# A change to a kernel

A Trainium2 kernel in raw Bass. Each change is traced through the code before it is run; then its result is given, and at the end why.

## The inputs

From the reference program:

~~~python
kernel_name = 'mk_gps_d1_gnn_r8_08c565'
~~~

The reference program's inputs, by name, type and shape:

~~~text
x: float32 [6250, 256]
src: int32 [100000]
dst: int32 [100000]
edge_attr_64: float32 [100000, 64]
node_vec1: float32 [6250, 1]
L0_gnn_W_self: float32 [256, 256]
L0_gnn_W_func: float32 [256, 256]
L0_gnn_W_att: float32 [1, 576]
L0_mix_Wq: float32 [256, 256]
L0_mix_bq: float32 [256]
L0_mix_Wk: float32 [256, 256]
L0_mix_bk: float32 [256]
L0_mix_Wv: float32 [256, 256]
L0_mix_bv: float32 [256]
L0_mix_Wo: float32 [256, 256]
L0_mix_bo: float32 [256]
L0_mix_W1: float32 [256, 1024]
L0_mix_b1: float32 [1024]
L0_mix_W2: float32 [1024, 256]
L0_mix_b2: float32 [256]
L0_mix_ln1_g: float32 [256]
L0_mix_ln1_b: float32 [256]
L0_mix_ln2_g: float32 [256]
L0_mix_ln2_b: float32 [256]
L0_ffn_router_w1: float32 [256, 128]
L0_ffn_router_b1: float32 [128]
L0_ffn_router_w2: float32 [128, 6]
L0_ffn_router_b2: float32 [6]
L0_ffn_expert_w1: float32 [6, 256, 256]
L0_ffn_expert_b1: float32 [6, 256]
L0_ffn_expert_w2: float32 [6, 256, 256]
L0_ffn_expert_b2: float32 [6, 256]
L0_ffn_expert_w3: float32 [6, 256, 256]
L0_ffn_expert_b3: float32 [6, 256]
~~~

## The kernel

This version passes the check below. Parts that the changes do not touch are left out, as marked.

~~~python
from contextlib import ExitStack
import concourse.bass as bass
from concourse import mybir
F32 = mybir.dt.float32
I32 = mybir.dt.int32
U32 = mybir.dt.uint32
BF16 = mybir.dt.bfloat16
F32R = mybir.dt.float32r
ALU = mybir.AluOpType
ACT = mybir.ActivationFunctionType
AX = mybir.AxisListType
N, D = 6250, 256
# ... lines 13 to 15 left out
GROUPS = N // GROUP
# ... lines 17 to 19 left out
STEPS = 850
# ... lines 21 to 23 left out
RUN = 17
RUNS = STEPS // RUN
RING = 3 * RUN
ROW = D + 2
# ... lines 28 to 35 stand in the diff
         for by, at, first in (("dve", BY_DVE, 1), ("pe", BY_PE, -1))}
FF = 1024
FC = FF // 128
# ... lines 39 to 41 left out
ZS = STEPS // GROUPS
# ... lines 43 to 53 left out
PRODUCTS = [("blocks", 0, 0), ("blocks", 0, 1)] + [(kind, g, j) for i in range(1, GROUPS + 1) for kind, g, j in
# ... lines 55 to 57 left out
READ_BY = {"func": "scored", "kv": "p1_phi", "index": "a_done", "blocks": "spread"}
# ... lines 59 to 67 left out
T = 128
# ... lines 69 to 82 left out
class Own:
    def __init__(self, eng, sem, per, group):
        self.eng, self.sem, self.per, self.group, self.k = eng, sem, per, group, 0
    def did(self, ins):
        ins.then_inc(self.sem, 1)
        self.k += 1
    def settle(self):
        self.eng.wait_ge(self.sem, self.group * self.per + self.k)
    def end(self):
        assert self.k == self.per, (self.k, self.per)
def freed(eng, sem, count):
    if not (isinstance(count, int) and count <= 0):
        eng.wait_ge(sem, count)
def repeated(eng, n, body, first=0, peeled=1):
    for i in range(first, first + peeled):
        body(i)
    with eng.Fori(first + peeled, n) as i:
        body(i)
def build(nc, x, src, dst, attr, wselfT, wfuncT, wfunc, att_nodes, att_edge, wq, wk, wv, wo, w1, w2,
# ... lines 102 to 104 left out
    with ctx:
        def sb(name, shape, dt=F32, stack=ctx):
            return stack.enter_context(nc.sbuf_tensor(name, shape, dt))
        sems = {}
        def s(name):
            if name not in sems:
                sems[name] = ctx.enter_context(nc.semaphore(name))
            return sems[name]
# ... lines 113 to 138 left out
        iota_p = sb("iota_p", [128, 1])
# ... lines 140 to 182 left out
        before = sb("before", [TABLES, 1])
# ... lines 184 to 235 left out
        st2, mv2 = sb("st2", [R, 2, 6]), sb("mv2", [R, 2, 2])
# ... lines 237 to 274 left out
        rel_oh = sb("rel_oh", [128, RUN * R + 3], BF16, stack=place)
# ... lines 276 to 294 left out
        def pt(b):
# ... lines 296 to 316 left out
        def scored(k, what):
            return ORDER["dve" if what in BY_DVE else "pe"][k, what] if k >= 0 else 0
        def runs_at(n):
            return [(k, n + LEAD - RUN * k) for k in range(max(0, (n + LEAD) // RUN - 1), min(RUNS, (n + LEAD) // RUN + 1))]
# ... lines 321 to 324 left out
        def _(sp):
# ... lines 326 to 406 left out
            def relative_in(k):
                freed(sp, s("k_pe"), scored(k - 1, "s2"))
                load("rel_in", rel_oh[:, 0:RUN * R], rel_d[RUN * k:RUN * (k + 1)].rearrange("t e -> (t e)")[None, :].to_broadcast([128, RUN * R]))
            def run_in(k):
                h = k % 2
                freed(sp, s("k_dve"), scored(k - 2, "p"))
# ... lines 413 to 424 left out
            def mix_in(g):
                freed(sp, s("l_self_ps"), g)
                load("m_xnT", xnT_in.rearrange("p c n -> p (c n)"),
                     xnT_d[bass.ds(g, 1)].rearrange("g p n -> (g p) n"))
                freed(sp, s("m_xb"), g)
                load_rows("m_xn", xn_in, rows_of(xn_rows, g))
            def self_out(g):
                sp.wait_ge(s("l_self"), g + 1)
                load_rows("self_out", rows_of(self_rows, g), l_self)
            def mix_out(g):
                sp.wait_ge(s("m_out"), g + 1)
                load_rows("m_stored", rows_of(mix_rows, g), m_o)
            def whole_in(g):
                freed(sp, s("m_out"), g)
                load_rows("m_whole", m_x, rows_of(x, g))
                load_rows("m_whole", m_xr, rows_of(xn_rows, g))
            fill_v = [t.rearrange("(g a p) d -> g p a d", a=FILLS[p], p=128) for p, t in enumerate(sorted_d)]
            mix_in(0)
            sp.wait_ge(s("ew_in"), 16 * CS)
            load("ews_out", ews_d.rearrange("(q c) e -> q (c e)", c=CS), ew_l)
            sp.wait_ge(s("ews_out"), 16)
            run_in(0)
# ... lines 447 to 466 stand in the diff
                    for p, n in enumerate(FILLS):
                        load("filled", fill_v[p][bass.ds(i, 1)].rearrange("g p a d -> (g p) a d"),
# ... lines 469 to 485 left out
            mix_out(GROUPS - 1)
# ... lines 487 to 523 left out
        def _(pool):
            own = Own(pool, s("pool_own"), 0, 0)
            iota = dict(allow_small_or_imprecise_dtypes=True)
# ... lines 527 to 549 left out
            pool.iota(iota_p[:], [[0, 1]], base=0, channel_multiplier=1, **iota).then_inc(s("consts"), 1)
# ... lines 551 to 598 left out
        def _(pe):
# ... lines 600 to 619 left out
            def bank_read(kind, g, j):
                n = SLOT[kind, g, j] - len(ROTATION)
                if n >= 0:
                    was, g0, j0 = PRODUCTS[n]
                    pe.wait_ge(s(READ_BY[was]), g0 + 1 if was == "index" else 2 * g0 + j0 + 1)
            def transposes(g):
                pe.wait_ge(s("normed"), g + 1)
                freed(pe, s("columns"), g)
                for c in range(2):
                    for j in range(2):
                        last = pe.transpose(pt(2)[:, c, j * R:(j + 1) * R], n_x[g % LN][:, j, c * 128:(c + 1) * 128],
# ... lines 631 to 664 left out
            for i in range(GROUPS + 3):
# ... lines 666 to 674 left out
                if i == GROUPS + 2:
                    pe.wait_ge(s("scored"), 2 * GROUPS)
# ... lines 677 to 698 left out
            def queries(g):
                pe.wait_ge(s("m_xnT"), 16 * (g + 1))
                freed(pe, s("l_self"), g)
                for o in range(2):
                    for c in range(2):
                        last = mm(pt(0)[:, o, :], wq_s[:, c, o * 128:(o + 1) * 128], xnT_in[:, c, :], c == 0, c == 1)
                last.then_inc(s("m_q"), 1)
            def self_part(g):
                pe.wait_ge(s("m_qread"), 2 * (g + 1))
                pe.wait_ge(s("m_min"), 2 * (g + 1))
                for j in range(2):
                    for c in range(2):
                        last = mm(pr_(0)[:, j, :], xnT_in[:, c, j * R:(j + 1) * R], wself_s[:, c, :], c == 0, c == 1)
                last.then_inc(s("l_self_ps"), 1)
            def attention(g):
                pe.wait_ge(s("m_phi"), g + 1)
                freed(pe, s("m_yT"), g)
                for o in range(2):
                    last = mm(pt(1)[:, o, :], ksbd[:, o, :], m_n[:, o, :], True, True)
                last.then_inc(s("m_nd"), 1)
            def project(g):
                pe.wait_ge(s("m_att"), g + 1)
                for j in range(2):
                    for c in range(2):
                        last = mm(pr_(1)[:, j, :], m_e[:, c, j * R:(j + 1) * R], wo_s[:, c, :], c == 0, c == 1)
                last.then_inc(s("m_o_ps"), 1)
            def turn(g):
                pe.wait_ge(s("m_y"), g + 1)
                for c in range(2):
                    for j in range(2):
                        last = pe.transpose(pt(1)[:, c, j * R:(j + 1) * R], m_y[:, j, c * 128:(c + 1) * 128],
                                            ident[0:R, 0:R])
                last.then_inc(s("m_T"), 1)
            def hidden(g, f):
                pe.wait_ge(s("m_yT"), g + 1)
                freed(pe, s("m_hread"), g * 8 + f - 1)
                for c in range(2):
                    last = mm(bank[5 + f % 2][:, 0:GROUP], w1_s[:, c, f * 128:(f + 1) * 128], m_yT[:, c, :], c == 0, c == 1)
                last.then_inc(s("m_h"), 1)
            def down(g, j, h):
                if h == 0:
                    pe.wait_ge(s("m_hread"), g * 8 + 8)
                if j == 0 and h == 0:
                    freed(pe, s("m_z2"), g)
                for f in range(h * FC // 2, (h + 1) * FC // 2):
                    last = mm(pr_(7)[:, j, :], m_h[:, f, j * R:(j + 1) * R], w2_s[:, f, :], f == 0, f == FC - 1)
# ... lines 745 to 751 stand in the diff
                last.then_inc(s("k_pe"), 1)
            def turn_scores(k):
                pe.wait_ge(s("k_dve"), scored(k, "u1"))
                pe.transpose(k_turn, k_u[:], ident[0:R, 0:R]).then_inc(s("k_pe"), 1)
            def ends(k):
                pe.wait_ge(s("k_dve"), scored(k, "sb"))
                mm(k_ends[:, 0:RUN], k_b[:, 0:1], ident[0:RUN, 0:RUN], True, True)
                mm(k_ends[:, RUN:2 * RUN], k_b[:, R - 1:R], ident[0:RUN, 0:RUN], True, True).then_inc(s("k_pe"), 1)
            def carried(k):
                pe.wait_ge(s("k_dve"), scored(k, "row"))
                mm(k_col, k_rows[0:1, 0, :], ones_row[:, 0:1], True, True)
                mm(k_moved, ones_row[:, 0:R], k_rows[0:1, 2, :], True, True).then_inc(s("k_pe"), 1)
            def turn_back(k):
                pe.wait_ge(s("k_dve"), scored(k, "p"))
                pe.transpose(k_far, k_e[:], ident[0:RUN, 0:RUN]).then_inc(s("k_pe"), 1)
            def scores(n):
                for k, at in reversed(runs_at(n)):
                    for what, do in (("s2", look_up), ("ut", turn_scores), ("fl", ends), ("col", carried), ("pt", turn_back)):
# ... lines 770 to 817 stand in the diff
            pe.wait_ge(s("kvbd"), 4)
            for c in range(2):
                last = pe.transpose(bank[7][:, c * 128:(c + 1) * 128], kvbd[:, c, :], ident[:])
            last.then_inc(s("kv_done"), 1)
            attention(0)
# ... lines 823 to 825 left out
            last.then_inc(s("kv_done"), 1)
            pe.wait_ge(s("wself"), 2)
            pe.wait_ge(s("kvbd"), 6)
# ... lines 829 to 838 stand in the diff
                pe.wait_ge(s(f"group_in{k}"), 32 * GIN[k] + 96 * (g // CBUF + 1))
                to = pr_(2 + 2 * (g % 2))
                mm(to, ident[0:R, 0:R], c_xn[k], True, False)
                pe.wait_ge(s("c_have"), 2 * g + 2)
                mm(to, ident[0:R, 0:R], c_self[k], False, True).then_inc(s("c_gnn"), 1)
            def norm_turn(g):
                pe.wait_ge(s("normed"), GROUPS + 2 * (g + 1))
                freed(pe, s("c_xT"), g)
                for c in range(2):
                    for j in range(2):
                        last = pe.transpose(pt(1)[:, c, j * R:(j + 1) * R],
# ... lines 850 to 945 left out
        def _(act):
# ... lines 947 to 952 left out
            def n_rstd(g):
                m, l, r = (mv, lnv, rstd) if g % 2 == 0 else (mv2, lnv2, rstd2)
# ... lines 955 to 959 left out
            def n_columns(g):
# ... lines 961 to 963 left out
                act.activation(n_xT[g % XB], pt(2), ACT.Copy).then_inc(s("columns"), 1)
            def func_copy(g, j):
# ... lines 966 to 971 left out
                act.activation(sc[:, 2 * g + j:2 * g + j + 1], of[0:R, D + 1:D + 2], ACT.Copy).then_inc(s("scored"), 1)
# ... lines 973 to 1009 left out
            def m_queries(g):
                act.wait_ge(s("m_min"), 2 * (g + 1))
                freed(act, s("m_o_ps"), g)
                act.activation(m_e, m_q, ACT.Exp).then_inc(s("m_exp"), 1)
                freed(act, s("m_phi"), g)
                for o in range(2):
                    act.activation(m_r[:, o], pt(0)[:, o], ACT.Relu, bias=bq_c[:, o:o + 1]).then_inc(s("m_qread"), 1)
            def m_norm(g):
                ln_rstd(GROUPS + g, "var", "ln", "rstd", mv, lnv, rstd)
            def m_turn(g):
                act.wait_ge(s("m_T"), g + 1)
                freed(act, s("m_h"), g * 8)
                act.activation(m_yT, pt(1), ACT.Copy).then_inc(s("m_yT"), 1)
            def m_hidden(g, f):
                act.wait_ge(s("m_h"), g * 8 + f + 1)
                freed(act, s("m_d"), 2 * g)
                act.activation(m_h[:, f], bank[5 + f % 2][:, 0:GROUP], ACT.Relu, bias=b1_c[:, f:f + 1]).then_inc(s("m_hread"), 1)
            def m_norm2(g):
                ln_rstd(g, "m_var2", "m_ln2", "m_rstd2", mv2, lnv2, rstd2)
# ... lines 1029 to 1032 left out
            def shares(n):
                k, z = divmod(n, RUN)
                if z == 0:
                    act.wait_ge(s("k_dve"), scored(k, "ap"))
# ... lines 1037 to 1039 left out
            def rescale(k):
                act.wait_ge(s("k_dve"), scored(k, "cm"))
# ... lines 1042 to 1053 left out
            def selections(i, z0, z1):
                for z in range(z0, z1):
                    select(i * ZS + z)
# ... lines 1057 to 1079 stand in the diff
                freed(act, s("self_out"), 32 * i)
                act.activation(l_self, pr_(0), ACT.Copy).then_inc(s("l_self"), 1)
            act.wait_ge(s("w2_in"), 16 * LOADS_MIX)
            m_queries(0)
            self_copy(0)
            def clear(a, b):
                return act.activation(acc[:, a:b], zeros[0:R, 0:1].to_broadcast([R, b - a]), ACT.Copy).then_inc(s("cleared"), 1)
            m_norm(0)
            act.wait_ge(s("kv_done"), 1)
            act.wait_ge(s("ew_out"), 16)
            act.wait_ge(s("tables_out"), 48)
            clear(LROW + 4, BLOCKS * (D + 1) // 2)
            m_turn(0)
# ... lines 1093 to 1102 stand in the diff
                act.wait_ge(s(f"group_in{k}"), 32 * GIN[k] + 96 * (g // CBUF + 1))
                for j in range(2):
                    act.activation(c_self[k][:, j], c_self[k][:, j], ACT.Copy,
# ... lines 1106 to 1112 left out
            def norm_copy(g):
                act.wait_ge(s("c_T1"), g + 1)
                freed(act, s("c_rh_ps"), g - 1)
                act.activation(c_xT[g % 2], pt(1), ACT.Copy).then_inc(s("c_xT"), 1)
# ... lines 1117 to 1186 left out
        def _(v):
            t = Own(v, s("tab_own"), 0, 0)
            def p1_statistics(g):
                own = Own(v, s("p1a_own"), 2, g)
                v.wait_ge(s(f"group_in{g % LN}"), 32 * (g // LN + 1))
                st_, mv_ = (st, mv) if g % 2 == 0 else (st2, mv2)
# ... lines 1193 to 1198 left out
                own.end()
            def p1_norm(g):
                v.wait_ge(s("var"), 2 * g + 2)
                v.wait_ge(s("rstd"), g + 1)
                m, r = (mv, rstd) if g % 2 == 0 else (mv2, rstd2)
# ... lines 1204 to 1250 left out
            for c in range(CS):
                ins = v.tensor_scalar(blocks_oh[:, c, :], iota_h[0:QS, :], tabs[:, 3, c:c + 1], None, ALU.is_equal)
# ... lines 1253 to 1302 left out
            def carry_gates():
                v.wait_ge(s("pre_in"), 32)
                first, end, lst, rel, end0, lst0 = (gates[:, k, :] for k in range(TABLES + 2))
                run_on, carry, where = (gates[:, TABLES + 2 + k, :] for k in range(3))
                t.did(v.tensor_tensor(carry, first, end0, ALU.is_equal))
# ... lines 1308 to 1310 left out
                t.did(v.tensor_tensor(first, first, end, ALU.is_equal))
# ... lines 1312 to 1318 left out
            def pack_blocks():
# ... lines 1320 to 1323 left out
                each = blk_f.rearrange("p (g z) -> p g z", z=ZS)
# ... lines 1325 to 1329 left out
                n = ZS - 3 * PACK
                t.did(v.scalar_tensor_tensor(to[:, :, 0:n], each[:, :, 3 * PACK:ZS], 262144.0, to[:, :, 0:n], ALU.mult, ALU.add))
# ... lines 1332 to 1342 left out
            v.memset(rel_oh[:, RUN * R:], 0.0).then_inc(s("v_ones"), 1)
# ... lines 1344 to 1366 left out
            def parts(whole, part, sem):
                for k in range(PART):
                    v.tensor_copy(part(k), whole(0)).then_inc(s(sem), 1)
                    if k < PART - 1:
                        v.wait_ge(s(sem), k + 1)
                        t.did(v.tensor_copy(whole(1), part(k)))
# ... lines 1373 to 1397 left out
            def blocks_of(i):
                _, values = nc.values_load_multi_w_load_instructions(
                    blk_pk[:, bass.ds(i * PACK, PACK)], engines=[mybir.EngineType.DVE], min_val=0, max_val=(1 << 24) - 1,
                    skip_runtime_bounds_check_because="four numbers below 64 each, packed by pack_blocks")
                return [((values[z % PACK] >> (6 * (z // PACK))) & 63).with_bounds(min_val=0, max_val=BLOCKS - 1) for z in range(ZS)]
            def spread_of(own, z, st_, j):
                own.did(v.bn_stats(st_[:, j, :], z[:, j, :]))
            def mean_var(own, st_, mv_, sem):
                own.settle()
                apart(v, "past")
                for j in range(2):
                    v.bn_aggr(mv_[:, j, :], st_[:, j, :]).then_inc(s(sem), 1)
# ... lines 1410 to 1413 left out
            def m_clip(g):
                v.wait_ge(s("m_q"), g + 1)
                freed(v, s("m_exp"), g)
                for o in range(2):
                    v.tensor_scalar(m_q[:, o], pt(0)[:, o], bq_c[:, o:o + 1], 0.0, ALU.add,
                                    ALU.min).then_inc(s("m_min"), 1)
            def m_sum(g):
                v.wait_ge(s("m_exp"), g + 1)
                v.wait_ge(s("m_qread"), 2 * g + 2)
                freed(v, s("m_nd"), g)
                v.tensor_tensor(m_n, m_e, m_r, ALU.add).then_inc(s("m_phi"), 1)
            def m_den(g):
                own = Own(v, s("ma_own"), 3, g)
                v.wait_ge(s("m_nd"), g + 1)
                own.did(v.tensor_scalar(m_q, pt(1), 1e-6, None, ALU.add))
                return own
# ... lines 1430 to 1433 left out
            def m_quotient(own, g):
                own.settle()
                own.end()
                freed(v, s("m_o_ps"), g)
                v.tensor_tensor(m_e, m_n, m_q, ALU.mult).then_inc(s("m_att"), 1)
            def m_attention(g):
                own = m_den(g)
                m_inverse(own, 0)
                m_inverse(own, 1)
                m_quotient(own, g)
            def m_biased(g):
                v.wait_ge(s("m_xn"), 32 * (g + 1))
                freed(v, s("m_T"), g)
                by_row(xn_in, m_z, 0, ALU.add).then_inc(s("m_xb"), 1)
            def m_residual(g):
                v.wait_ge(s("m_xb"), g + 1)
                v.wait_ge(s("m_o_ps"), g + 1)
                v.tensor_tensor(m_z, pr_(1), m_z, ALU.add).then_inc(s("m_z"), 1)
            def m_spread(g, own, j):
                v.wait_ge(s("m_z"), g + 1)
                spread_of(own, m_z, st, j)
            def m_scaled(g, own, j):
                v.wait_ge(s("rstd"), GROUPS + g + 1)
                scaled(own, m_z, mv, rstd, j)
# ... lines 1458 to 1460 left out
            def m_normed(own):
                own.settle()
                own.end()
                by_row(m_z, m_y, 2, ALU.add).then_inc(s("m_y"), 1)
            def m_affine(g):
                own = Own(v, s("mb_own"), 5, g)
                m_spread(g, own, 0)
                m_spread(g, own, 1)
                mean_var(own, st, mv, "var")
                m_scaled(g, own, 0)
                m_scaled(g, own, 1)
                m_gained(own)
                m_normed(own)
            def m_keep(g):
                v.wait_ge(s("m_y"), g + 1)
                freed(v, s("m_z2"), g)
                by_row(m_y, m_yb, 3, ALU.add).then_inc(s("m_yb"), 1)
            def m_down(g):
                v.wait_ge(s("m_d"), 2 * (g + 1))
                v.wait_ge(s("m_yb"), g + 1)
                freed(v, s("m_affine"), g)
                v.tensor_tensor(m_z2, pr_(7), m_yb, ALU.add).then_inc(s("m_z2"), 1)
            def m_spread2(g, own, j):
                v.wait_ge(s("m_z2"), g + 1)
                spread_of(own, m_z2, st2, j)
            def m_scaled2(g, own, j):
                v.wait_ge(s("m_rstd2"), g + 1)
                scaled(own, m_z2, mv2, rstd2, j)
            def m_gained2(own):
                own.settle()
                own.did(by_row(m_z2, m_z2, 4, ALU.mult))
            def m_normed2(g, own):
                own.settle()
                v.wait_ge(s("m_stored"), 32 * (g + 1))
                by_row(m_z2, m_o, 5, ALU.add).then_inc(s("m_affine"), 1)
            def m_whole(g, own):
                v.wait_ge(s("m_whole"), 64 * (g + 1))
                own.did(v.tensor_tensor(m_x, m_x, m_xr, ALU.add))
            def m_last(g, own):
                v.wait_ge(s("m_affine"), g + 1)
                own.settle()
                own.end()
                v.tensor_tensor(m_o, m_o, m_x, ALU.add).then_inc(s("m_out"), 1)
            def second_half(g):
                own = Own(v, s("mc_own"), 6, g)
                own.k = 2
                return own
            v.wait_ge(s("kv_done"), 2)
            v.tensor_copy(kvbd[:], bank[7][:, 0:2 * 128].rearrange("p (c n) -> p c n", c=2)).then_inc(s("kvbd"), 1)
            m_clip(0)
            m_sum(0)
# ... lines 1512 to 1514 left out
            m_biased(0)
            m_residual(0)
# ... lines 1517 to 1525 stand in the diff
            def of_source(k):
                v.wait_ge(s("k_dve"), scored(k, "u0"))
                v.wait_ge(s(f"rows_in{k % 3}"), 16 * RUN * (k // 3 + 1))
                v.tensor_tensor(k_u[:], k_u[:], ring[:, RUN * (k % 3):RUN * (k % 3 + 1), D + 1], ALU.add).then_inc(s("k_dve"), 1)
            def of_edge(k):
                v.wait_ge(s("k_pe"), scored(k, "ut"))
                v.wait_ge(s(f"run_in{k % 2}"), 64 * (k // 2 + 1))
                v.tensor_tensor(k_e[:], k_turn, rowt[:, k % 2, 1, 0:R], ALU.add).then_inc(s("k_dve"), 1)
            def leaky(k):
                v.wait_ge(s("k_dve"), scored(k, "t"))
                v.scalar_tensor_tensor(k_e[:], k_e[:], 0.01, k_e[:], ALU.mult, ALU.max).then_inc(s("k_dve"), 1)
            def forward(k):
                v.wait_ge(s("k_dve"), scored(k, "le"))
                v.tensor_tensor_scan(k_f[:], rowt[:, k % 2, 0, 0:R], k_e[:], -BIG, ALU.add, ALU.max).then_inc(s("k_dve"), 1)
            def backward(k):
                v.wait_ge(s("k_dve"), scored(k, "sf"))
                v.tensor_tensor_scan(k_b[:, ::-1], rowt[:, k % 2, 0, R:0:-1], k_f[:, ::-1], -BIG, ALU.add, ALU.max).then_inc(s("k_dve"), 1)
            def running(k):
                v.wait_ge(s("k_pe"), scored(k, "fl"))
                here, was = k_m[:, k % 2, :], k_m[:, (k + 1) % 2, :]
                if k:
                    v.tensor_copy(here[:, 0:1], was[:, RUN:RUN + 1]).then_inc(s("k_dve"), 1)
                else:
                    v.memset(here[:, 0:1], -BIG).then_inc(s("k_dve"), 1)
                v.tensor_tensor_scan(here[:, 1:], ctab[:, k % 2, 0, :], k_ends[:, RUN:2 * RUN], was[:, RUN:RUN + 1] if k else -BIG,
                                     ALU.add, ALU.max).then_inc(s("k_dve"), 1)
            def carries(k):
                v.wait_ge(s("k_dve"), scored(k, "run"))
                was = k_m[:, k % 2, 0:RUN]
                v.tensor_tensor(k_rows[:, 0, :], was, ctab[:, k % 2, 1, :], ALU.add).then_inc(s("k_dve"), 1)
                v.tensor_tensor(k_rows[:, 1, :], k_ends[:, 0:RUN], was, ALU.max).then_inc(s("k_dve"), 1)
                v.wait_ge(s("k_dve"), scored(k, "max"))
                v.tensor_tensor(k_rows[:, 2, :], k_rows[:, 1, :], was, ALU.subtract).then_inc(s("k_dve"), 1)
            def moved(k):
                v.wait_ge(s("k_pe"), scored(k, "col"))
                v.tensor_copy(k_mi[:], k_col).then_inc(s("k_dve"), 1)
                freed(v, s("k_corr"), k)
                v.scalar_tensor_tensor(k_cm[:], frel[:, k % 2, :], iota_p[0:R], k_moved, ALU.is_equal, ALU.mult).then_inc(s("k_dve"), 1)
            def whole_max(k):
                v.wait_ge(s("k_dve"), scored(k, "mi"))
                v.tensor_tensor_scan(k_f[:], rowt[:, k % 2, 0, 0:R], k_b[:], k_mi[:], ALU.add, ALU.max).then_inc(s("k_dve"), 1)
            def below_max(k):
                v.wait_ge(s("k_dve"), scored(k, "f2"))
                v.tensor_tensor(k_e[:], k_e[:], k_f[:], ALU.subtract).then_inc(s("k_dve"), 1)
            def kept(k):
                v.wait_ge(s("k_pe"), scored(k, "pt"))
                freed(v, s("onehot"), RUN * (k - 1))
# ... lines 1573 to 1580 stand in the diff
                    if at == BY_DVE["t"]:
                        of_edge(k)
                        leaky(k)
                    if at == BY_DVE["sf"]:
                        forward(k)
                    if at == BY_DVE["sb"]:
                        backward(k)
                    if at == BY_DVE["run"]:
                        running(k)
                    if at == BY_DVE["row"]:
                        carries(k)
                    if at == BY_DVE["mi"]:
                        moved(k)
                    if at == BY_DVE["f2"]:
                        whole_max(k)
                    if at == BY_DVE["p"]:
                        below_max(k)
                    if at == BY_DVE["ap"]:
                        kept(k)
            def steps(i, at, z0, z1):
# ... lines 1601 to 1611 stand in the diff
                    freed(v, s("summed"), n)
# ... lines 1613 to 1650 stand in the diff
                steps(i, at, 12, 14)
                if more:
# ... lines 1653 to 1679 stand in the diff
                steps(i, at, 26, 27)
# ... lines 1681 to 1706 stand in the diff
            o.did(v.tensor_scalar(rden, den, 0.5, None, ALU.max))
            v.tensor_scalar(have, den, 0.0, None, ALU.is_gt).then_inc(s("have"), 1)
            v.tensor_scalar(tri, iota_r[:], iota_p[0:R], None, ALU.is_gt).then_inc(s("have"), 1)
# ... lines 1710 to 1754 left out
            def row(p, k):
# ... lines 1756 to 1758 left out
            def route_scores(p):
                v.wait_ge(s("c_lg"), GROUP0[p] + PARTS[p])
                o.did(v.tensor_reduce(row(p, 0), blocks_in(p, lg_b), AX.X, ALU.max))
                o.settle()
                v.tensor_tensor(wide(p, r_pr), blocks_in(p, lg_b), along(p, 0), ALU.subtract).then_inc(s("r_dve"), 1)
            def route_shares(p):
                pr = wide(p, r_pr)
                v.wait_ge(s("r_act"), 2 * p + 1)
                o.did(v.tensor_reduce(row(p, 1), pr, AX.X, ALU.add))
                o.settle()
                o.did(v.reciprocal(row(p, 1), row(p, 1)))
# ... lines 1770 to 1772 left out
            def route_best(p, k):
                oh, pr = wide(p, r_oh[k]), wide(p, r_pr)
                o.did(v.tensor_reduce(row(p, k), pr, AX.X, ALU.max))
                o.settle()
                o.did(v.tensor_tensor(oh, pr, along(p, k), ALU.is_equal))
                o.settle()
                o.did(v.tensor_tensor(oh, oh, each(p, six), ALU.mult))
                o.settle()
                o.did(v.tensor_reduce(row(p, 2), oh, AX.X, ALU.min))
                o.settle()
                o.did(v.tensor_tensor(oh, each(p, six), along(p, 2), ALU.is_equal))
                o.settle()
                if k == 0:
                    o.did(v.scalar_tensor_tensor(pr, oh, -2.0, pr, ALU.mult, ALU.add))
                    o.settle()
                else:
                    v.tensor_tensor(row(p, 3), row(p, 1), row(p, 0), ALU.subtract).then_inc(s("r_dve"), 1)
# ... lines 1790 to 1799 left out
            def route_weights(p):
                w_ = blocks_in(p, rt_w)
                v.wait_ge(s("r_act"), 2 * p + 2)
                o.did(v.tensor_scalar(row(p, 5), row(p, 4), 1.0, None, ALU.add))
                o.settle()
                o.did(v.reciprocal(w_[:, :, 0], row(p, 5)))
                o.settle()
                o.did(v.tensor_tensor(w_[:, :, 1], w_[:, :, 0], row(p, 4), ALU.mult))
# ... lines 1808 to 1828 left out
            def route_slots(p):
# ... lines 1830 to 1833 left out
                for k in range(2):
                    o.did(v.tensor_reduce(row(p, 6 + k), wide(p, r_oh[k]), AX.X, ALU.add))
# ... lines 1836 to 1839 left out
                for k in range(2):
                    o.did(v.tensor_copy(blocks_in(p, rt_i)[:, :, k], row(p, 6 + k)))
# ... lines 1842 to 1893 left out
            for i in range(-3, ALL_TILES):
# ... lines 1895 to 1898 left out
                if i < 0:
                    continue
# ... lines 1901 to 1927 left out
def lay_out(i):
# ... lines 1929 to 1931 left out
    col = lambda b: c(b.reshape(-1, 128).T)
    return dict(
# ... lines 1934 to 1938 left out
        bq=col(a["L0_mix_bq"]), b1=col(a["L0_mix_b1"]),
        bkv=c(np.concatenate([a["L0_mix_bk"], a["L0_mix_bv"]])[None]),
        rowvecs=c(np.stack([a["L0_mix_" + k] for k in ("bo", "ln1_g", "ln1_b", "b2", "ln2_g", "ln2_b")])),
        rw1=a["L0_ffn_router_w1"], rb1=col(a["L0_ffn_router_b1"]), rw2=a["L0_ffn_router_w2"], rb2=a["L0_ffn_router_b2"][None],
# ... lines 1943 to 1946 left out
def kernel(**inputs):
    import concourse.bacc as bacc
    from concourse.bass_utils import run_bass_kernel_spmd as run
# ... lines 1950 to 1957 left out
~~~

## The check

Each version is built for the chip and then run in the instruction-level simulator with its race detector on. The run must end, and the outputs must be finite and agree with the reference within bounds. A version can fail by a data race, a semaphore race, a deadlock, NaN or inf, wrong values, a read of memory that it has not written, or a refusal by the build. The simulator fills memory that was never written with NaN and refuses most reads of bytes that still belong to an earlier tile.

## Change 1, to the kernel above

~~~diff
--- before.py
+++ after.py
@@ -28,8 +28,8 @@
 LEAD = 36
 RIN = [(RUNS + 2 - k) // 3 for k in range(3)] + [0]
 TABLES = 4
-BY_DVE = dict(oh=0, u0=8, u1=8, t=11, le=11, sf=12, sb=13, start=16, run=16, min=17, max=17, row=17, mi=20, cm=20, f2=21, p=22, ap=25)
-BY_PE = dict(s2=2, ut=10, fl=15, col=19, pt=24)
+BY_DVE = dict(oh0=0, oh1=1, oh2=2, oh3=3, u0=8, u1=8, t=11, le=11, sf=12, sb=13, start=16, run=16, min=17, max=17, row=17, mi=20, cm=20, f2=21, p=22, ap=25)
+BY_PE = dict(s2=5, ut=10, fl=15, col=19, pt=24)
 CORR = 23
 ORDER = {by: {w: n + 1 for n, w in enumerate(sorted(((k, what) for k in range(RUNS) for what in at),
                                                     key=lambda w: (RUN * w[0] + at[w[1]], first * w[0], list(at).index(w[1]))))}
@@ -447,20 +447,16 @@
             run_in(1)
             relative_in(1)
             sp.wait_ge(s("zrow"), 1)
-            mix_in(1)
-            self_out(0)
-            whole_in(0)
             for i in range(GROUPS):
-                if i < GROUPS - 2:
-                    mix_in(i + 2)
                 if i < GROUPS - 1:
-                    self_out(i + 1)
+                    mix_in(i + 1)
+                self_out(i)
                 if i < GROUPS - 1:
                     run_in(2 * i + 2)
                     relative_in(2 * i + 2)
-                if i < GROUPS - 1:
-                    mix_out(i)
-                    whole_in(i + 1)
+                if i:
+                    mix_out(i - 1)
+                whole_in(i)
                 if i < GROUPS - 1:
                     run_in(2 * i + 3)
                     relative_in(2 * i + 3)
@@ -745,7 +741,7 @@
                 if h == 1:
                     last.then_inc(s("m_d"), 1)
             def look_up(k):
-                pe.wait_ge(s("k_dve"), scored(k, "oh"))
+                pe.wait_ge(s("k_dve"), scored(k, "oh3"))
                 for z in range(RUN):
                     q, c = divmod(RUN * k + z, CS)
                     last = mm(k_look[:, PART * z:PART * (z + 1)], rel_oh[0:R, z * R:z * R + 128], s2_p[:, c * QS + q, :], True, True)
@@ -770,48 +766,40 @@
                         if at == BY_PE[what]:
                             do(k)
             def step(n):
-                scores(n)
                 pe.wait_ge(s("onehot"), n + 1)
                 freed(pe, s("summed"), n - 1)
                 mm(bank[3 + n % 2][0:R, 0:D + 1], onehot[:, n % AHEAD, :], ring[:, n % RING, 0:D + 1], True, True).then_inc(s("stepped"), 1)
+                scores(n)
             def steps(i, z0, z1):
                 for z in range(z0, z1):
-                    if i < 0:
-                        scores(i * ZS + z)
-                    else:
-                        step(i * ZS + z)
+                    step(i * ZS + z)
             def body(i, more=True):
                 steps(i, 0, 1)
                 if more:
-                    queries(i + 2)
+                    queries(i + 1)
                 steps(i, 1, 3)
                 for f in range(FC):
-                    if i + 1 < GROUPS:
-                        hidden(i + 1, f)
+                    hidden(i, f)
                     steps(i, 3 + f, 4 + f)
                 if more:
-                    attention(i + 2)
+                    attention(i + 1)
                 steps(i, 11, 12)
                 if more:
-                    self_part(i + 2)
+                    self_part(i + 1)
                 steps(i, 12, 13)
-                if i + 1 < GROUPS:
-                    down(i + 1, 0, 0)
+                down(i, 0, 0)
                 steps(i, 13, 15)
-                if i + 1 < GROUPS:
-                    down(i + 1, 0, 1)
+                down(i, 0, 1)
                 steps(i, 15, 18)
                 if more:
-                    project(i + 2)
+                    project(i + 1)
                 steps(i, 18, 20)
-                if i + 1 < GROUPS:
-                    down(i + 1, 1, 0)
+                down(i, 1, 0)
                 steps(i, 20, 22)
-                if i + 1 < GROUPS:
-                    down(i + 1, 1, 1)
+                down(i, 1, 1)
                 steps(i, 22, 30)
                 if more:
-                    turn(i + 2)
+                    turn(i + 1)
                 steps(i, 30, ZS)
             pe.wait_ge(s("w2_in"), 16 * LOADS_MIX)
             queries(0)
@@ -829,10 +817,10 @@
             project(0)
             self_part(0)
             turn(0)
-            for n in range(-LEAD, -ZS):
+            for n in range(-LEAD, 0):
                 scores(n)
-            for i in range(-1, GROUPS):
-                body(i, i < GROUPS - 2)
+            for i in range(GROUPS):
+                body(i, i < GROUPS - 1)
             def residual(g):
                 k = g % CBUF
                 freed(pe, s("c_r"), 2 * (g - 1))
@@ -1057,23 +1045,21 @@
             def body(i, more=True):
                 selections(i, 0, 3)
                 for f in range(FC):
-                    if i + 1 < GROUPS:
-                        m_hidden(i + 1, f)
+                    m_hidden(i, f)
                     if more and f == 0:
-                        m_queries(i + 2)
+                        m_queries(i + 1)
                     selections(i, 3 + f, 4 + f)
                 selections(i, 11, 12)
                 if more:
-                    self_copy(i + 2)
+                    self_copy(i + 1)
                 selections(i, 12, 22)
                 if more:
-                    m_norm(i + 2)
+                    m_norm(i + 1)
                 selections(i, 22, 31)
                 if more:
-                    m_turn(i + 2)
+                    m_turn(i + 1)
                 selections(i, 31, 32)
-                if i + 1 < GROUPS:
-                    m_norm2(i + 1)
+                m_norm2(i)
                 selections(i, 32, ZS)
             def self_copy(i):
                 act.wait_ge(s("l_self_ps"), i + 1)
@@ -1093,10 +1079,10 @@
             clear(BLOCKS * (D + 1) // 2, BLOCKS * (D + 1))
             act.wait_ge(s("ews_out"), 16)
             clear(0, LROW + 4)
-            for n in range(-LEAD, -ZS):
+            for n in range(-LEAD, 0):
                 select(n)
-            for i in range(-1, GROUPS):
-                body(i, i < GROUPS - 2)
+            for i in range(GROUPS):
+                body(i, i < GROUPS - 1)
             def have_self(g):
                 k = g % CBUF
                 act.wait_ge(s("have"), 1)
@@ -1517,9 +1503,10 @@
             m_affine(0)
             m_keep(0)
             v.memset(zrow, 0.0).then_inc(s("zrow"), 1)
-            def one_hot(k):
+            def one_hot(k, piece):
                 v.wait_ge(s("rel_in"), 16 * (k + 1))
-                v.tensor_scalar(rel_oh[:], rel_oh[:], iota_p[:], None, ALU.is_equal).then_inc(s("k_dve"), 1)
+                part = rel_oh[:].rearrange("p (q n) -> p q n", q=4)[:, piece, :]
+                v.tensor_scalar(part, part, iota_p[:], None, ALU.is_equal).then_inc(s("k_dve"), 1)
             def of_target(k):
                 v.wait_ge(s("k_pe"), scored(k, "s2"))
                 v.tensor_reduce(k_u[:], k_look[0:R].rearrange("p (z k) -> p z k", k=PART), AX.X, ALU.add).then_inc(s("k_dve"), 1)
@@ -1573,8 +1560,9 @@
                 v.tensor_scalar(a_p[:, k % 2, :], k_far, LEAST, None, ALU.max).then_inc(s("k_dve"), 1)
             def scores(n):
                 for k, at in runs_at(n):
-                    if at == BY_DVE["oh"]:
-                        one_hot(k)
+                    for piece in range(4):
+                        if at == BY_DVE[f"oh{piece}"]:
+                            one_hot(k, piece)
                     if at == BY_DVE["u0"]:
                         of_target(k)
                         of_source(k)
@@ -1601,11 +1589,6 @@
                 for z in range(z0, z1):
                     n = i * ZS + z
                     k, y = divmod(n, RUN)
-                    scores(n)
-                    if n < 0:
-                        continue
-                    if n == 0:
-                        v.wait_ge(s("cleared"), 3)
                     if y == 0:
                         v.wait_ge(s("k_corr"), k + 1)
                     v.wait_ge(s("stepped"), n + 1)
@@ -1613,38 +1596,39 @@
                     to = accv[:, bass.ds(at[z], 1), :].rearrange("p b n -> p (b n)")
                     v.scalar_tensor_tensor(to, to, corr[:, k % 2, y:y + 1], bank[3 + n % 2][0:R, 0:D + 1], ALU.mult,
                                            ALU.add).then_inc(s("summed"), 1)
+                    scores(n)
             def body(i, more=True):
-                was = i >= 0
-                at = blocks_of(i) if i >= 0 else None
+                was = not (isinstance(i, int) and i == 0)
+                at = blocks_of(i)
                 steps(i, at, 0, 2)
                 if was:
-                    old = second_half(i)
-                    m_scaled2(i, old, 0)
-                    m_scaled2(i, old, 1)
+                    old = second_half(i - 1)
+                    m_scaled2(i - 1, old, 0)
+                    m_scaled2(i - 1, old, 1)
                 steps(i, at, 2, 3)
                 if more:
-                    m_clip(i + 2)
+                    m_clip(i + 1)
                 steps(i, at, 3, 4)
                 if was:
                     m_gained2(old)
                 steps(i, at, 4, 5)
                 if more:
-                    m_sum(i + 2)
+                    m_sum(i + 1)
                 steps(i, at, 5, 6)
                 if was:
-                    m_normed2(i, old)
+                    m_normed2(i - 1, old)
                 steps(i, at, 6, 7)
                 if was:
-                    m_whole(i, old)
+                    m_whole(i - 1, old)
                 steps(i, at, 7, 8)
                 if was:
-                    m_last(i, old)
+                    m_last(i - 1, old)
                 steps(i, at, 8, 9)
                 if more:
-                    m_biased(i + 2)
+                    m_biased(i + 1)
                 steps(i, at, 9, 11)
                 if more:
-                    att = m_den(i + 2)
+                    att = m_den(i + 1)
                 steps(i, at, 11, 12)
                 if more:
                     m_inverse(att, 0)
@@ -1653,27 +1637,26 @@
                     m_inverse(att, 1)
                 steps(i, at, 14, 15)
                 if more:
-                    m_quotient(att, i + 2)
+                    m_quotient(att, i + 1)
                 steps(i, at, 15, 19)
                 if more:
-                    m_residual(i + 2)
+                    m_residual(i + 1)
                 steps(i, at, 19, 20)
                 if more:
-                    mid = Own(v, s("mb_own"), 5, i + 2)
-                    m_spread(i + 2, mid, 0)
+                    mid = Own(v, s("mb_own"), 5, i + 1)
+                    m_spread(i + 1, mid, 0)
                 steps(i, at, 20, 21)
                 if more:
-                    m_spread(i + 2, mid, 1)
+                    m_spread(i + 1, mid, 1)
                 steps(i, at, 21, 22)
                 if more:
                     mean_var(mid, st, mv, "var")
                 steps(i, at, 22, 24)
-                if i + 1 < GROUPS:
-                    m_down(i + 1)
+                m_down(i)
                 steps(i, at, 24, 25)
                 if more:
-                    m_scaled(i + 2, mid, 0)
-                    m_scaled(i + 2, mid, 1)
+                    m_scaled(i + 1, mid, 0)
+                    m_scaled(i + 1, mid, 1)
                 steps(i, at, 25, 26)
                 if more:
                     m_gained(mid)
@@ -1681,26 +1664,31 @@
                 if more:
                     m_normed(mid)
                 steps(i, at, 27, 28)
-                if i + 1 < GROUPS:
-                    end = Own(v, s("mc_own"), 6, i + 1)
-                    m_spread2(i + 1, end, 0)
+                end = Own(v, s("mc_own"), 6, i)
+                m_spread2(i, end, 0)
                 steps(i, at, 28, 29)
-                if i + 1 < GROUPS:
-                    m_spread2(i + 1, end, 1)
+                m_spread2(i, end, 1)
                 steps(i, at, 29, 30)
-                if i + 1 < GROUPS:
-                    mean_var(end, st2, mv2, "m_var2")
+                mean_var(end, st2, mv2, "m_var2")
                 if more:
                     steps(i, at, 30, 32)
-                    m_keep(i + 2)
+                    m_keep(i + 1)
                     steps(i, at, 32, ZS)
                 else:
                     steps(i, at, 30, ZS)
             v.memset(mark[:], 0.0).then_inc(s("m_stored"), 32)
-            for n in range(-LEAD, -ZS):
+            v.wait_ge(s("cleared"), 3)
+            for n in range(-LEAD, 0):
                 scores(n)
-            for i in range(-1, GROUPS):
-                body(i, i < GROUPS - 2)
+            for i in range(GROUPS):
+                body(i, i < GROUPS - 1)
+            old = second_half(GROUPS - 1)
+            m_scaled2(GROUPS - 1, old, 0)
+            m_scaled2(GROUPS - 1, old, 1)
+            m_gained2(old)
+            m_normed2(GROUPS - 1, old)
+            m_whole(GROUPS - 1, old)
+            m_last(GROUPS - 1, old)
             v.wait_ge(s("summed"), STEPS)
             den = accv[:, :, D]
             o = Own(v, s("c_own"), 0, 0)
~~~

### Trace

1. Hunks in diff order.
   - Tables: `oh=0` becomes `oh0..oh3` at 0 to 3, and `s2` moves from 2 to 5.
   - SP: the mix loads, `self_out`, `mix_out` and `whole_in` move one group later.
   - PE: `look_up` waits on `oh3`, `scores(n)` follows the step, and the mix helpers take `i` and `i + 1`.
   - PE and ACT: the prologues run -36..-1, and the bodies run 0..24.
   - DVE: `one_hot` is cut into four pieces of `rel_oh`, and `scores` follows the accumulate.
   - DVE: the `cleared` wait moves ahead, the bodies shift by one group, and a tail finishes group 24.

2. Shapes. ZS = 34 with STEPS = 850 gives GROUPS = 25 and GROUP = 250, so R = 125. `rel_oh` has 17·125 + 3 = 2128 columns, and 2128 / 4 = 532. `"p (q n) -> p q n", q=4` therefore divides exactly. Each piece starts at a multiple of 1064 bytes and is a plain SBUF VectorE operand with a [128,1] scalar. Input and output are the same bytes, with no partial overlap. The reads of `look_up` end at 16·125 + 128 = 2128, the end of `rel_oh`, and piece 3 covers the pad that `v.memset(rel_oh[:, RUN*R:], 0.0)` wrote. Closed.

3. Does the count order match the issue order? ORDER sorts DVE by 17k + at, then ascending k, then dict position. `runs_at(n)` yields ascending k. Pieces 0 to 3 sit at distinct offsets, each with one `then_inc(s("k_dve"), 1)`. At n + 36 = 17k + 3, run k-1 is at 20, so `mi` and `cm` come first and `oh3` of run k follows, as in the sort. On PE, offsets 5, 10, 15, 19, 24 reduce modulo 17 to 5, 10, 15, 2, 7, so no two meet. Counts agree.

4. Could `rel_oh` be overwritten early? `relative_in(k)` waits `scored(k - 1, "s2")`, and that look-up waited for `oh3` of k-1. VectorE is a strict FIFO, so the count at `oh3` covers pieces 0 to 2. Piece 0 of run k waits `rel_in` 16(k+1). All directions are closed.

5. Is a PSUM bank shared by the `k_` tensors at risk from the later `s2`? Their placement is left out, so take the worst case of one bank. `s2(k)` starts after `oh3(k)`, hence after `moved(k-1)` has read `k_col` and `k_moved`, and after `carries(k-1)` at 17k + 0. The next DVE PSUM read is `kept(k-1)` at 17k + 8, which waits `pt` at 17k + 7, issued after `s2` on PE; the Trainium skill's PSUM page says matmuls complete in program order. `of_target(k)` follows in the same n. The next PE write, `ut` at 10, waits `u1`. No simultaneous access even then.

6. Does moving `scores(n)` behind the step make a cycle? PE dependencies lie at least one n back: s2 5 on oh3 3, ut 10 on u1 8, fl 15 on sb 13, col 19 on row 17, pt 24 on p 22. DVE ones do too: u0 8 on s2 5, t 11 on ut 10, run 16 on fl 15, mi 20 on col 19, ap 25 on pt 24. DVE step n needs PE step n, which needs PE scores only through n-1, and these need DVE scores through n-3. `step` needs `summed` n-1. No cycle. `ap` of run k is at n = 17k - 11 and `cm` at 17k - 16, ahead of run k's first step.

7. DVE prologue. n = -2 and -1 reach pieces 0 and 1 of run 2, needing `rel_in` 48. SP must pass `mix_in(1)` (needs `l_self_ps` 1 and `m_xb` 1, both from prologues), `self_out(0)`, `run_in(2)` (p of run 0, n = -14) and `relative_in(2)` (s2 of run 1, n = -14). All are earlier. The new `cleared` wait needs ACT's three clears, whose printed waits (among them `m_T` 1 from `turn(0)`, `ews_out`, `kv_done`, `ew_out` and `tables_out`) depend on no score. Closed.

8. SP later trips.
   - i = 0: `run_in(3)` and `relative_in(3)` wait for n = 3; run 3 begins at 15.
   - i = 1: `mix_in(2)` needs self part 1, body 0 z = 12. `run_in(4)` and `relative_in(4)` wait for n = 20; run 4 begins at 32. `mix_out(0)` waits `m_out` 1, which body 1 gives after step 41. Then run 5 waits for n = 37, and it begins at 49. In time.
   - i = 24: `self_out(24)`, `mix_out(23)`, `whole_in(24)`. The tail's `m_normed2(24)` needs `m_stored` 32·25: the memset's 32 plus 24 stores. `m_whole(24)` needs 64·25, met. `mix_out(24)` follows.

9. Does ACT wait for PE around a cycle in body i? PE `hidden(i, f)` precedes step 3+f; ACT `m_hidden(i, f)` precedes selection 3+f, so PE needs only earlier selections. `m_queries(i+1)` needs `m_clip` after step 2. `self_copy` needs `self_part` after step 11 and precedes selection 12. `m_norm` needs `var` after step 21, `m_turn` needs step 29, and `m_norm2` needs `m_var2` after step 29. Each is satisfied by selections already issued. `m_down(i)` comes after step 23, and PE finishes `down(i,1,1)` after step 21.

10. Are mix buffers still guarded? `m_yb` for i+1 at z = 32 waits `m_z2` i+1, set at z = 24 of the same body. `m_z2` is freed by `m_affine` i, from z = 6. `m_o`, `m_x` and `l_self` wait on `m_stored`, `m_out` and `self_out`. Own counts for `mc_own`: two spreads, two scaled, one gain, one whole add = 6, and the second half restarts at k = 2. The first body skips the second half, and the tail supplies group 24.

11. The tail now runs after the last `summed` increment. Could a hidden load keyed to `summed` overwrite `m_z2` or `m_x`? The lines before `mix_out(GROUPS - 1)` are left out. Of the printed lines, `have` comes after the tail on DVE, and the SP store waits `m_out` 25. Nothing printed shows an overwrite.

12. Weighing. No printed line fails. The riskiest new access is the PE read of the four-piece `rel_oh`, closed by `pe.wait_ge(s("k_dve"), scored(k, "oh3"))`. The remaining doubt is buffer reuse around the tail in unseen lines. The forecast is a pass.

Verdict before the run: it passes the check (chance of passing: 81 in 100).

### Result

The version passed the check.

## Why change 1 passed

A near version deadlocked:

~~~text
DeadlockException: Deadlock detected!
simulate(): machine quiescent with 6 timeline(s) still parked — deadlock:
  Core 0: PE waits for SP, SP waits for PE.
  Core 0: PE is stuck at I-7113 (EventSemaphore, just before kernel.py:601): m_xnT (Sem142) is 16 and must be >= 32. SP I-416 (DMACopy, kernel.py:327) would add 16, but comes 2 instructions after I-413, where SP is stuck; 23 more instructions would add to it.
  Core 0: SP is stuck at I-413 (DMACopy, kernel.py:327): k_pe (Sem138) is 0 and must be >= 1. PE I-7138 (Matmult, kernel.py:601) would add 1, but comes 23 instructions after I-7113, where PE is stuck; 249 more instructions would add to it.
[cut]
~~~

From that version to this one (the hunks that bear on the fault; 7 others are left out):

~~~diff
--- before.py
+++ after.py
@@ -448,18 +448,14 @@
             relative_in(1)
             sp.wait_ge(s("zrow"), 1)
-            mix_in(1)
-            self_out(0)
-            whole_in(0)
             for i in range(GROUPS):
-                if i < GROUPS - 2:
-                    mix_in(i + 2)
                 if i < GROUPS - 1:
-                    self_out(i + 1)
+                    mix_in(i + 1)
+                self_out(i)
                 if i < GROUPS - 1:
                     run_in(2 * i + 2)
                     relative_in(2 * i + 2)
-                if i < GROUPS - 1:
-                    mix_out(i)
-                    whole_in(i + 1)
+                if i:
+                    mix_out(i - 1)
+                whole_in(i)
                 if i < GROUPS - 1:
                     run_in(2 * i + 3)
@@ -771,46 +767,38 @@
                             do(k)
             def step(n):
-                scores(n)
                 pe.wait_ge(s("onehot"), n + 1)
                 freed(pe, s("summed"), n - 1)
                 mm(bank[3 + n % 2][0:R, 0:D + 1], onehot[:, n % AHEAD, :], ring[:, n % RING, 0:D + 1], True, True).then_inc(s("stepped"), 1)
+                scores(n)
             def steps(i, z0, z1):
                 for z in range(z0, z1):
-                    if i < 0:
-                        scores(i * ZS + z)
-                    else:
-                        step(i * ZS + z)
+                    step(i * ZS + z)
             def body(i, more=True):
                 steps(i, 0, 1)
                 if more:
-                    queries(i + 2)
+                    queries(i + 1)
                 steps(i, 1, 3)
                 for f in range(FC):
-                    if i + 1 < GROUPS:
-                        hidden(i + 1, f)
+                    hidden(i, f)
                     steps(i, 3 + f, 4 + f)
                 if more:
-                    attention(i + 2)
+                    attention(i + 1)
                 steps(i, 11, 12)
                 if more:
-                    self_part(i + 2)
+                    self_part(i + 1)
                 steps(i, 12, 13)
-                if i + 1 < GROUPS:
-                    down(i + 1, 0, 0)
+                down(i, 0, 0)
                 steps(i, 13, 15)
-                if i + 1 < GROUPS:
-                    down(i + 1, 0, 1)
+                down(i, 0, 1)
                 steps(i, 15, 18)
                 if more:
-                    project(i + 2)
+                    project(i + 1)
                 steps(i, 18, 20)
-                if i + 1 < GROUPS:
-                    down(i + 1, 1, 0)
+                down(i, 1, 0)
                 steps(i, 20, 22)
-                if i + 1 < GROUPS:
-                    down(i + 1, 1, 1)
+                down(i, 1, 1)
                 steps(i, 22, 30)
                 if more:
-                    turn(i + 2)
+                    turn(i + 1)
                 steps(i, 30, ZS)
             pe.wait_ge(s("w2_in"), 16 * LOADS_MIX)
@@ -830,8 +818,8 @@
             self_part(0)
             turn(0)
-            for n in range(-LEAD, -ZS):
+            for n in range(-LEAD, 0):
                 scores(n)
-            for i in range(-1, GROUPS):
-                body(i, i < GROUPS - 2)
+            for i in range(GROUPS):
+                body(i, i < GROUPS - 1)
             def residual(g):
                 k = g % CBUF
~~~

The easiest break is the start-up ring between PE and SP. `relative_in(1)` does `freed(sp, s("k_pe"), scored(k - 1, "s2"))`, so it needs run 0's look-up, `k_pe` 1. `mix_in(1)` comes later on SP, and `queries(1)` does `pe.wait_ge(s("m_xnT"), 16 * (g + 1))`, that is 32.

With `s2=5` and `LEAD = 36`, `look_up(0)` falls at n = -31. The tables are outside the near version's diff, so it already had `s2=5`. Its PE prologue `range(-LEAD, -ZS)` ran only n = -36 and -35. Its body(-1) ran n = -34, then `queries(i + 2)` = `queries(1)`, with `look_up(0)` only at z = 3. The message agrees: PE holds at `m_xnT` 16 of 32, SP at `k_pe` 0 of 1, each one's release queued behind the other. The waits in the code decide it.

This version's PE prologue `for n in range(-LEAD, 0): scores(n)` issues `look_up(0)` before body(0), and `queries(1)` comes only in that body. SP can then pass `relative_in(1)` and reach `mix_in(1)`.

The passing kernel had `s2=2`: n = -34, run by `steps(i, 0, 1)` ahead of `queries(1)`.

The trace in hindsight. The forecast was right. Step 7 came nearest: it put run 1's s2 at n = -14 inside the prologue and listed SP's order. It started that list at `mix_in(1)`, though, and never walked `relative_in(1)`, whose wait is run 0's look-up at n = -31, against `queries(1)`. That ring is the one the near version closed, so it was covered only by implication. Steps 6 and 8 recount correctly: n = 3, 20 and 37 for the run loads.

Step 11 rested on left-out lines before `mix_out(GROUPS - 1)`, and the result settles those for the simulator. Step 5 took the worst case for the left-out placement of the `k_` tensors, so it did not depend on it. No chip run is shown.

To carry over. When a look-up that frees a load is moved later in a software pipeline, recompute the n at which its first run issues, and check that no wait earlier on that engine needs a load queued behind the freed one.
